# A change to a kernel

A Trainium2 kernel in raw Bass. Each change is traced through the code before it is run; then its result is given, and at the end why.

## The kernel

This version passes the check below. Parts that the changes do not touch are left out, as marked.

~~~python
from contextlib import ExitStack
import concourse.bass as bass
from concourse import mybir
F32 = mybir.dt.float32
BF16 = mybir.dt.bfloat16
ALU = mybir.AluOpType
ACT = mybir.ActivationFunctionType
AX = mybir.AxisListType.X
P = 128
D = 256
KT = D // P
TOK = 4096
EPS = 1e-5
SERIES = 1.0 / 32
# ... lines 15 to 17 left out
CT = DI // P
NS = 16
R = 16
DC = 4
T = 1024
TT = T // P
CHUNKS = 2
BATCH = 2
HALF = 512
EU = P // NS
GC = 32
JU = GC // EU
QU = P // GC
UNITS = CT * JU * QU
TU = JU * QU
PARTS = 3
# ... lines 34 to 38 left out
C_CB = C_CW + CT * DC
C_DTB = C_CB + CT
# ... lines 41 to 47 left out
    def add(self, name):
        self.held.append(self.nc.alloc_semaphore(name))
        return self.held[-1]
# ... lines 51 to 54 left out
class Chain:
    def __init__(self, eng, sem, base=0):
        self.eng, self.sem, self.base, self.n = eng, sem, base, 0
    def add(self, ins):
        ins.then_inc(self.sem, 1)
        self.n += 1
        return self.n
    def wait(self, n=None):
        self.eng.wait_ge(self.sem, self.base + (self.n if n is None else n))
    def link(self, ins):
        self.add(ins)
        self.wait()
def first_norm(nc, x, r0):
    TG = 8
    NG = TOK // P // TG
    xv = x.rearrange("(g i p) d -> g p i d", i=TG, p=P)
    rv = r0.rearrange("(g i p) d -> g p i d", i=TG, p=P)
    with ExitStack() as ctx:
        sb = lambda n, s, d=F32: ctx.enter_context(nc.sbuf_tensor(n, s, d))
        signals = Signals(nc)
        sem = signals.add
        xt = sb("n0_x", [P, NG, TG, D])
        st = sb("n0_stats", [P, TG, 6])
        mv = sb("n0_meanvar", [P, NG, TG, 2])
        ve = sb("n0_vareps", [P, NG, TG])
        half = sb("n0_minushalf", [P, TG])
        rs = sb("n0_rstd", [P, NG, TG])
# ... lines 82 to 88 left out
        with nc.Block() as block:
# ... lines 90 to 98 left out
            def _(dve):
                own = Chain(dve, s_v)
                for g in range(NG):
                    dve.wait_ge(s_ld[g], 16)
                    first = own.n
# ... lines 104 to 126 left out
def second_norm(nc, x, r, out, norm_in):
    TG = 8
    NG = TOK // P // TG
    xv = x.rearrange("(g i p) d -> g p i d", i=TG, p=P)
    rv = r.rearrange("(g i p) d -> g p i d", i=TG, p=P)
    ov = out.rearrange("(g i p) d -> g p i d", i=TG, p=P)
    with ExitStack() as ctx:
        sb = lambda n, s, d=F32: ctx.enter_context(nc.sbuf_tensor("n1_" + n, s, d))
# ... lines 135 to 137 left out
        xt = sb("x", [P, NG, TG, D])
        rt = sb("r", [P, NG, TG, D])
        st = sb("stats", [P, TG, 6])
        mv = sb("meanvar", [P, NG, TG, 2])
        ve = sb("vareps", [P, NG, TG])
        half = sb("minushalf", [P, TG])
        rs = sb("rstd", [P, NG, TG])
# ... lines 145 to 147 left out
        with nc.Block() as block:
# ... lines 149 to 159 left out
            def _(dve):
                own = Chain(dve, s_v)
                dve.wait_ge(s_w, 16)
                for g in range(NG):
                    first = own.n
# ... lines 165 to 183 left out
            def _(pool):
# ... lines 185 to 187 left out
                for g in range(NG):
# ... lines 189 to 191 left out
                    pool.tensor_tensor(xt[:, g], xt[:, g], wb[:, 1:2].to_broadcast([P, TG, D]), ALU.add)\
                        .then_inc(s_xb, 1)
        signals.clear()
def mamba(nc, r, packs, dtw_in, consts):
    ident_in, selj_in, sely_in, selbc_in = consts
    rv = r.rearrange("(s i p) d -> s p i d", i=TT, p=P)
    stack = nc.dram_tensor("dt_u_stack", [CT, 2, PARTS * GC, QU, T], BF16, kind="Internal").ap()
    with ExitStack() as ctx:
        sb = lambda n, s, d=F32: ctx.enter_context(nc.sbuf_tensor(n, s, d))
        signals = Signals(nc)
        sem = signals.add
        W = sb("weights", [P, C_ALL])
        DTW = sb("dt_weights", [R, DI])
        ident = sb("ident", [P, P])
        selj = sb("unit_select", [PARTS * GC, JU, P], BF16)
# ... lines 207 to 213 stand in the diff
        half = sb("minushalf", [P, TT])
        rs = sb("ln_rstd", [P, TT])
        hT = sb("h_feat", [P, KT, T])
        dbl = sb("dt_B_C", [R + 2 * NS, T])
        xp = sb("conv_in", [P, CT, DC - 1 + T])
        halo = sb("conv_halo", [P, CHUNKS + 1, CT, DC - 1])
        xc = sb("conv_out", [P, CT, T])
        sz = sb("silu_z", [P, CT, T])
        brep = sb("B_rep", [P, T])
        crep = sb("C_rep", [P, T])
        stk = sb("stacks", [PARTS * GC, 2, 2, QU, T], BF16)
        small = [sb(f"small_e{k}", [P, T], mybir.dt.uint8) for k in range(2)]
        carry = sb("h_carry", [P, CHUNKS + 1, UNITS])
        H, DB, HC = 4, 4, 8
        ring = sb("ring", [P, H + DB + HC, T])
        h = ring[:, 0:H]
        dbu = ring[:, H:H + DB]
        hc = ring[:, H + DB:]
        xh = ring[:, 0:2].rearrange("p a t -> p (a t)").rearrange("p (i d) -> p i d", d=D)
        tmp = [ring[:, 7 * k:7 * k + 4] for k in range(2)]
# ... lines 234 to 241 stand in the diff
        WR = 2 * QU * 16
        STEPS = BATCH * CHUNKS
# ... lines 244 to 249 stand in the diff
                sp.dma_start(selbc[:], selbc_in).then_inc(S["const"], 16)
                with sp.Fori(0, LAYERS) as l:
                    sp.wait_ge(S["res"], l * STEPS * TT)
                    sp.sem_inc(S["sp_on"], 1)
                    sp.wait_ge(S["ygate"], l * STEPS * CT)
                    sp.dma_start(W[:], packs[l]).then_inc(S["w_ld"], 16)
                    sp.dma_start(DTW[:], dtw_in[l]).then_inc(S["w_ld"], 16)
                    with sp.Fori(0, BATCH) as b:
                        with sp.Fori(0, CHUNKS) as c:
# ... lines 259 to 265 stand in the diff
                                        sp.wait_ge(S["st_ld"], s * CT * 32)
                                        sp.sem_inc(S["sp_on"], 1)
                                        sp.wait_ge(S["u_rep"], s * UNITS)
                                        sp.sem_inc(S["sp_on"], 1)
                                    sp.wait_ge(S[name], s * CT + ct + 1)
                                    for q in range(QU):
# ... lines 272 to 320 stand in the diff
                                for k in range(DC):
                                    w = W[:, C_CW + m * DC + k:C_CW + m * DC + k + 1]
                                    if k == 0:
                                        ins = dve.tensor_scalar(xc[:, m], xp[:, m, 0:T], w,
                                                                W[:, C_CB + m:C_CB + m + 1], ALU.mult, ALU.add)
                                    else:
                                        ins = dve.scalar_tensor_tensor(xc[:, m], xp[:, m, k:k + T], w, xc[:, m],
                                                                       ALU.mult, ALU.add)
                                    if k < DC - 1:
                                        own.add(ins)
                                        own.wait()
                                    else:
# ... lines 333 to 370 stand in the diff
                            dve.sem_inc(S["dve_on"], 1)
                            def gate(ct, part):
                                if part == 0:
                                    dve.wait_ge(S["ysum"], (s * CT + ct + 1) * JU)
                                    dve.scalar_tensor_tensor(xc[:, ct], xc[:, ct], W[:, bass.ds(ct + C_DS, 1)],
                                                             flat(6, 2), ALU.mult, ALU.add).then_inc(S["ygate"], 1)
                                else:
                                    dve.wait_ge(S["ygate"], s * CT + ct + 1)
                                    dve.tensor_tensor(sz[:, ct], xc[:, ct], sz[:, ct], ALU.mult)\
                                       .then_inc(S["gated"], 1)
                            def scan_tile(ct, first):
                                n0 = (s * CT + ct) * TU
                                def inject(k):
                                    dve.wait_ge(S["u_rep"], n0 + k + 1)
# ... lines 385 to 388 left out
                                for k in range(TU):
                                    if k + 1 < TU:
                                        inject(k + 1)
                                    dve.wait_ge(S["decay"], n0 + k + 1)
                                    dve.wait_ge(S["dbu"], n0 + k + 1)
                                    dve.wait_ge(S["kept"], n0 if first and k < H else n0 + k - H + 1)
                                    dve.wait_ge(S["hc"], n0 if first and k < H else n0 + k - H + 1)
                                    dve.tensor_tensor_scan(h[:, k % H], flat(2 * (k % 2), 2), dbu[:, k % DB],
                                                           carry[:, c, bass.ds(ct * TU + k, 1)],
                                                           ALU.mult, ALU.add).then_inc(S["scan"], 1)
                                    if not first and k in (QU, QU + 1):
                                        gate(ct - 1, k - QU)
# ... lines 401 to 411 stand in the diff
                with act.Fori(0, LAYERS) as l:
                    act.wait_ge(S["w_ld"], (l + 1) * 32)
                    act.activation(A[:], W[:, C_A:C_A + UNITS], ACT.Exp).then_inc(S["A_exp"], 1)
                    act.wait_ge(S["A_rdy"], l + 1)
                    with act.Fori(0, BATCH) as b:
                        with act.Fori(0, CHUNKS) as c:
                            s = (l * BATCH + b) * CHUNKS + c
                            for hf in range(2):
                                act.wait_ge(S["tp"], s * 2 + hf + 1)
                                for kt in range(KT):
# ... lines 422 to 461 stand in the diff
                                               ACT.Copy).then_inc(S["kept"], 1)
                            def decay_tile(ct, first):
                                for k in range(TU):
                                    act.wait_ge(S["dt_rep"], (s * CT + ct) * TU + k + 1)
                                    act.activation(flat(2 * (k % 2), 2), flat(2 * (k % 2), 2), ACT.Exp,
                                                   scale=A[:, bass.ds(ct * TU + k, 1)]).then_inc(S["decay"], 1)
                                    if k >= 2:
                                        keep(ct, k - 2)
                                    elif not first:
                                        keep(ct - 1, TU + k - 2)
                            decay_tile(0, True)
                            with act.Fori(1, CT) as ct:
                                decay_tile(ct, False)
                            keep(CT - 1, TU - 2)
                            keep(CT - 1, TU - 1)
            @block.gpsimd
# ... lines 478 to 500 stand in the diff
                                    pool.wait_ge(S["scan"], (s * CT + ct) * TU + k + 1)
                                    pool.wait_ge(S["ysum"], (s * CT + ct) * JU + (0 if first and k < HC
                                                                                 else (k - HC) // QU + 1))
                                    pool.tensor_tensor(hc[:, k % HC], h[:, k % H], crep[:], ALU.mult)\
                                        .then_inc(S["hc"], 1)
# ... lines 506 to 558 stand in the diff
                                for hf in range(2):
# ... lines 560 to 565 stand in the diff
                            def rep_dt(ct, n0, k, first):
                                pe.wait_ge(S["scan"], n0 if first and k < 2 else n0 + k - 1)
                                for hf in range(2):
                                    ins = pe.matmul(flat(2 * (k % 2), 2)[:, hf * HALF:(hf + 1) * HALF], selj[:, k // QU],
                                                    stk[:, ct % 2, 0, k % QU, hf * HALF:(hf + 1) * HALF],
                                                    start=True, stop=True)
                                ins.then_inc(S["dt_rep"], 1)
                            def rep_u(ct, n0, k):
                                pe.wait_ge(S["dbu"], n0 + k)
                                for hf in range(2):
                                    ins = pe.matmul(flat(4, 2)[:, hf * HALF:(hf + 1) * HALF], selj[:, k // QU],
                                                    stk[:, ct % 2, 1, k % QU, hf * HALF:(hf + 1) * HALF],
                                                    start=True, stop=True)
                                ins.then_inc(S["u_rep"], 1)
                            def sum_states(n0, j, hf):
                                pe.wait_ge(S["hc"], n0 + QU * (j + 1))
                                for q in range(QU):
                                    ins = pe.matmul(PS[GC * q:GC * (q + 1), 6 + hf], sely[:, j],
                                                    hc[:, (QU * j + q) % HC, hf * HALF:(hf + 1) * HALF],
                                                    start=(j == 0), stop=(j == JU - 1))
                                if hf:
                                    ins.then_inc(S["ysum"], 1)
                            def states_tile(ct, first):
                                n0 = (s * CT + ct) * TU
# ... lines 590 to 612 stand in the diff
        signals.clear()
SL = 64
HD = 128
TOPK = 8
F_W1 = 0
# ... lines 618 to 623 left out
F_BV = F_B1 + 1
# ... lines 625 to 633 left out
def slots(nc, tag, x, out, pack, rows, ident_in):
# ... lines 635 to 639 left out
    with ExitStack() as ctx:
        sb = lambda n, s, d=F32: ctx.enter_context(nc.sbuf_tensor(tag + n, s, d))
        W = sb("weights", [P, F_ALL])
        RB = sb("bias_rows", [1, B_ALL])
        ident = sb("ident", [P, P])
        ones = sb("ones", [1, P])
        half = sb("minushalf", [P, TG])
# ... lines 647 to 652 left out
        st = sb("stats", [P, TG, 6])
        mv = sb("meanvar", [P, TG, 2])
        ve = sb("vareps", [P, TG])
        rs = sb("rstd", [P, TG])
        xn = [sb(f"xn{k}", [P, TG, D + 1]) for k in range(GB)]
        xnT = sb("xn_feat", [P, KT, TG * P])
        hT = sb("hidden_feat", [P, TG * P])
# ... lines 660 to 674 left out
        SVT = sb("slot_values_feat", [P, KT, P])
        SVo = sb("slot_out", [SL + 1, BATCH, D])
        yo = [sb(f"y{k}", [P, TG, D]) for k in range(GB)]
        PS = ctx.enter_context(nc.psum_tensor(tag + "psum", [P, 8, HALF], F32))
# ... lines 679 to 682 left out
        S = {n: signals.add(tag + n) for n in names}
# ... lines 684 to 686 left out
        with nc.Block() as block:
# ... lines 688 to 719 left out
                    pool.tensor_tensor(rs[:], ve[:], half[:], ALU.pow).then_inc(S["rs"], 1)
# ... lines 721 to 747 left out
                        dve.sem_inc(S["dve_on"], 1)
# ... lines 749 to 751 left out
                        dve.tensor_scalar(ve[:], mv[:, :, 1], EPS, None, ALU.add).then_inc(S["ve"], 1)
# ... lines 753 to 765 left out
                        dve.sem_inc(S["dve_on"], 1)
# ... lines 767 to 769 left out
                        dve.sem_inc(S["dve_on"], 1)
# ... lines 771 to 813 left out
            def _(act):
# ... lines 815 to 848 left out
                for kt in range(KT):
                    act.activation(SVT[:, kt], PS[:, 5, kt * P:(kt + 1) * P], ACT.Identity,
                                   bias=W[:, F_BV + kt:F_BV + kt + 1]).then_inc(S["SVT"], 1)
# ... lines 852 to 890 left out
                        pe.sem_inc(S["pe_on"], 1)
# ... lines 892 to 953 left out
WIN = 64
# ... lines 955 to 961 left out
A_BK = A_BQ + KT
A_HM = A_BK + KT
# ... lines 964 to 966 left out
def attention(nc, x, out, pack, mask_in, ident_in, identb_in):
    TG = 4
    C = TG * P
    NC_ = TOK // BATCH // C
# ... lines 971 to 975 left out
    with ExitStack() as ctx:
        sb = lambda n, s, d=F32: ctx.enter_context(nc.sbuf_tensor("a_" + n, s, d))
        W = sb("weights", [P, A_ALL])
        ident = sb("ident", [P, P])
        identb = sb("ident_bf16", [P, P], BF16)
        mask = sb("masks", [P, NC_, P], BF16)
        half = sb("minushalf", [P, TG])
        xg = sb("x", [P, 2, TG, D])
        xb = sb("x_bias", [P, 2, TG, D])
        st = sb("stats", [P, TG, 6])
        mv = sb("meanvar", [P, TG, 2])
        ve = sb("vareps", [P, TG])
        rs = sb("rstd", [P, TG])
        xn = sb("xn", [P, TG, D])
        xnT = sb("xn_feat", [P, KT, WIN + C])
        xh = sb("xn_halo", [P, NC_ + 1, KT, WIN])
# ... lines 992 to 996 left out
        pr = sb("probs", [P, 3, 4, P])
# ... lines 998 to 1002 left out
        PS = ctx.enter_context(nc.psum_tensor("a_psum", [P, 8, HALF], F32))
# ... lines 1004 to 1006 left out
        S = {n: signals.add("a_" + n) for n in names}
# ... lines 1008 to 1043 left out
                    pool.tensor_tensor(rs[:], ve[:], half[:], ALU.pow).then_inc(S["rs"], 1)
# ... lines 1045 to 1064 left out
                    dve.sem_inc(S["dve_on"], 1)
# ... lines 1066 to 1068 left out
                    dve.tensor_scalar(ve[:], mv[:, :, 1], EPS, None, ALU.add).then_inc(S["ve"], 1)
# ... lines 1070 to 1076 left out
                    dve.sem_inc(S["dve_on"], 1)
# ... lines 1078 to 1097 left out
                    def add(j):
                        n = s * TG + j + 1
                        dve.wait_ge(S["o_mm"], n)
                        dve.wait_ge(S["xb"], s + 1)
                        dve.tensor_tensor(yo[:, k, j], PS[:, 7, 0:D], xb[:, k, j], ALU.add).then_inc(S["o"], 1)
# ... lines 1103 to 1242 left out
                    def project(j):
                        n = s * TG + j + 1
                        pe.wait_ge(S["yT"], n)
                        pe.wait_ge(S["o"], n - 1)
                        for kt in range(KT):
                            ins = pe.matmul(PS[:, 7, 0:D], yT[:, j % 2, kt], W[:, A_P + kt * D:A_P + (kt + 1) * D],
                                            start=(kt == 0), stop=(kt == KT - 1))
                        ins.then_inc(S["o_mm"], 1)
# ... lines 1251 to 1299 left out
    return np.stack(packs), np.stack([w.T for w in f("dt_proj_w")]), unit_select, state_sum, bc_select
# ... lines 1301 to 1318 left out
    first = inner.copy()
# ... lines 1320 to 1332 left out
    ident = np.eye(P, dtype=np.float32)
# ... lines 1334 to 1346 left out
~~~

## The check

Each version is built for the chip and then run in the instruction-level simulator with its race detector on. The run must end, and the outputs must be finite and agree with the reference within bounds. A version can fail by a data race, a semaphore race, a deadlock, NaN or inf, wrong values, a read of memory that it has not written, or a refusal by the build. The simulator fills memory that was never written with NaN and refuses most reads of bytes that still belong to an earlier tile.

## Change 1, to the kernel above

~~~diff
--- before.py
+++ after.py
@@ -207,7 +207,7 @@
         sely = sb("state_sum", [P, JU, GC])
         selbc = sb("bc_select", [R + 2 * NS, 2, P])
         A = sb("A", [P, UNITS])
-        xt = sb("x_tok", [P, TT, D])
+        xt = sb("x_tok", [P, CHUNKS, TT, D])
         st = sb("ln_stats", [P, TT, 6])
         mv = sb("ln_meanvar", [P, TT, 2])
         ve = sb("ln_vareps", [P, TT])
@@ -234,8 +234,8 @@
         prt = [ring[:, 7 * k + 4:7 * k + 7].bitcast(BF16).rearrange("p a (b t) -> p (a b) t", t=T) for k in range(2)]
         PS = ctx.enter_context(nc.psum_tensor("psum", [P, 8, HALF], F32))
         flat = lambda a, n: PS[:, a:a + n].rearrange("p a t -> p (a t)")
-        names = ("const w_ld x_ld st_ld r_st half A_exp A_rdy zero gated dve dve_on pool_on pe_on sp_on ve rs xh tp hT "
-                 "in_mm xp sz conv xc dbl_mm dbl bc_mm bc dt_mm abs relu exp ln ser0 ser1 ser2 ser3 small log1p dt dt_hi dt_r "
+        names = ("const w_ld x_ld st_ld r_st half A_exp A_rdy zero gated stats dve dve_on pool_on pe_on sp_on ve rs xh tp hT "
+                 "x_mm z_mm xp sz conv xc dbl_mm dbl bc_mm bc dt_mm abs relu exp ln ser0 ser1 ser2 ser3 small log1p dt dt_hi dt_r "
                  "dt_mid dt_parts u u_hi u_r u_mid u_parts dt_rep u_rep decay dbu scan kept hc ysum ygate o_mm res").split()
         S = {n: sem("m_" + n) for n in names}
         st_wr = [sem(f"m_stacks_written{ct}") for ct in range(CT)]
@@ -244,6 +244,7 @@
         with nc.Block() as block:
             @block.sync
             def _(sp):
+                sp.dma_start(xt[:, 0], rv[0]).then_inc(S["x_ld"], 16)
                 sp.dma_start(ident[:], ident_in).then_inc(S["const"], 16)
                 sp.dma_start(selj[:], selj_in).then_inc(S["const"], 16)
                 sp.dma_start(sely[:], sely_in).then_inc(S["const"], 16)
@@ -259,7 +260,8 @@
                             bc_ = b * CHUNKS + c
                             s = l * STEPS + bc_
                             sp.wait_ge(S["r_st"], s * 16)
-                            sp.dma_start(xt[:], rv[bc_]).then_inc(S["x_ld"], 16)
+                            sp.wait_ge(S["x_ld"], (s + 1) * 16)
+                            sp.dma_start(xt[:, (c + 1) % CHUNKS], rv[(bc_ + 1) % STEPS]).then_inc(S["x_ld"], 16)
                             for ct in range(CT):
                                 for te, name in ((0, "dt_parts"), (1, "u_parts")):
                                     if ct == 0 and te == 0:
@@ -272,49 +274,54 @@
                                         src = prt[ct % 2][GC * q:GC * q + GC, PARTS * te:PARTS * te + PARTS]
                                         dst = stack[ct, te, :, q].rearrange("(a c) t -> c a t", c=GC)
                                         sp.dma_start(dst, src).then_inc(st_wr[ct], 16)
-                            for ct in range(CT):
+                                if ct == 1:
+                                    sp.wait_ge(st_wr[0], (s + 1) * WR)
+                                    for te2 in range(2):
+                                        sp.dma_start(stk[:, 0, te2], stack[0, te2]).then_inc(S["st_ld"], 16)
+                            for ct in range(1, CT):
                                 sp.wait_ge(st_wr[ct], (s + 1) * WR)
-                            for te in range(2):
-                                sp.dma_start(stk[:, 0, te], stack[0, te]).then_inc(S["st_ld"], 16)
                             with sp.Fori(1, CT) as ct:
                                 sp.wait_ge(S["u_rep"], (s * CT + ct - 1) * TU + 1)
                                 for te in range(2):
                                     sp.dma_start(stk[:, ct % 2, te], stack[ct, te]).then_inc(S["st_ld"], 16)
                             sp.wait_ge(S["res"], (s + 1) * TT)
-                            sp.dma_start(rv[bc_], xt[:]).then_inc(S["r_st"], 16)
+                            sp.dma_start(rv[bc_], xt[:, c]).then_inc(S["r_st"], 16)
                 sp.wait_ge(S["r_st"], LAYERS * STEPS * 16)
             @block.vector
             def _(dve):
                 for a in (halo, carry):
                     dve.memset(a[:], 0.0).then_inc(S["zero"], 1)
+                def stats(s, buf):
+                    own = Chain(dve, S["stats"], s * 2 * TT)
+                    dve.wait_ge(S["x_ld"], (s + 1) * 16)
+                    dve.sem_inc(S["dve_on"], 1)
+                    for i in range(TT):
+                        own.add(dve.bn_stats(st[:, i], xt[:, buf, i]))
+                    own.wait()
+                    dve.sem_inc(S["dve_on"], 1)
+                    for i in range(TT):
+                        own.add(dve.bn_aggr(mv[:, i], st[:, i]))
+                    own.wait()
+                    dve.tensor_scalar(ve[:], mv[:, :, 1], EPS, None, ALU.add).then_inc(S["ve"], 1)
+                def normalise(s, buf):
+                    dve.wait_ge(S["rs"], s + 1)
+                    dve.wait_ge(S["kept"], s * UNITS)
+                    dve.wait_ge(S["hc"], s * UNITS)
+                    for i in range(TT):
+                        dve.tensor_scalar(xh[:, i], xt[:, buf, i], mv[:, i, 0:1], rs[:, i:i + 1],
+                                          ALU.subtract, ALU.mult).then_inc(S["xh"], 1)
+                stats(0, 0)
+                normalise(0, 0)
                 with dve.Fori(0, LAYERS) as l:
                     dve.wait_ge(S["A_exp"], l + 1)
                     dve.tensor_scalar(A[:], A[:], -1.0, None, ALU.mult).then_inc(S["A_rdy"], 1)
                     with dve.Fori(0, BATCH) as b:
                         with dve.Fori(0, CHUNKS) as c:
                             s = (l * BATCH + b) * CHUNKS + c
-                            PRE = TT * 2 + 2 + CT * (DC - 1)
+                            PRE = 2 + CT * (DC - 1)
                             own = Chain(dve, S["dve"], s * PRE)
-                            dve.wait_ge(S["x_ld"], (s + 1) * 16)
-                            for i in range(TT):
-                                own.add(dve.bn_stats(st[:, i], xt[:, i]))
-                            for i in range(TT):
-                                if i == 0:
-                                    own.wait()
-                                    dve.sem_inc(S["dve_on"], 1)
-                                own.add(dve.bn_aggr(mv[:, i], st[:, i]))
-                            own.wait()
-                            dve.tensor_scalar(ve[:], mv[:, :, 1], EPS, None, ALU.add).then_inc(S["ve"], 1)
-                            dve.wait_ge(S["rs"], s + 1)
-                            dve.wait_ge(S["kept"], s * UNITS)
-                            dve.wait_ge(S["hc"], s * UNITS)
-                            for i in range(TT):
-                                dve.tensor_scalar(xh[:, i], xt[:, i], mv[:, i, 0:1], rs[:, i:i + 1],
-                                                  ALU.subtract, ALU.mult).then_inc(S["xh"], 1)
                             own.add(dve.tensor_copy(xp[:, :, 0:DC - 1], halo[:, c]))
                             for m in range(CT):
-                                dve.wait_ge(S["in_mm"], s * 2 * CT + m + 1)
-                                dve.tensor_copy(xp[:, m, DC - 1:], flat(4 + 2 * (m % 2), 2)).then_inc(S["xp"], 1)
                                 dve.wait_ge(S["xp"], s * CT + m + 1)
                                 if m == 0:
                                     own.wait()
@@ -333,38 +340,41 @@
                                         ins.then_inc(S["conv"], 1)
                             own.add(dve.tensor_copy(halo[:, 1], xp[:, :, T:]))
                             assert own.n == PRE
-                            for ct in range(CT):
-                                a, m, e, ll = (tmp[ct % 2][:, i] for i in range(4))
-                                pr = prt[ct % 2]
-                                n = s * CT + ct + 1
-                                dve.wait_ge(S["dt_mm"], n)
-                                dve.wait_ge(S["abs"], n)
-                                if ct >= 2:
-                                    dve.wait_ge(st_wr[ct - 2], (s + 1) * WR)
-                                dve.tensor_scalar(m, flat(2 * (ct % 2), 2), W[:, C_DTB + ct:C_DTB + ct + 1], 0.0,
-                                                  ALU.add, ALU.max).then_inc(S["relu"], 1)
-                                dve.wait_ge(S["exp"], n)
-                                dve.tensor_scalar(a, e, -1.0 / 4, 1.0 / 3, ALU.mult, ALU.add).then_inc(S["ser0"], 1)
-                                dve.tensor_scalar(small[ct % 2][:], e, SERIES, None, ALU.is_lt).then_inc(S["small"], 1)
-                                dve.wait_ge(S["ser1"], n)
-                                dve.scalar_tensor_tensor(a, a, -0.5, e, ALU.add, ALU.mult).then_inc(S["ser2"], 1)
-                                dve.wait_ge(S["ser2"], n)
-                                dve.scalar_tensor_tensor(a, a, 1.0, e, ALU.add, ALU.mult).then_inc(S["ser3"], 1)
-                                dve.wait_ge(S["ser3"], n)
-                                dve.wait_ge(S["small"], n)
-                                dve.wait_ge(S["ln"], n)
-                                dve.sem_inc(S["dve_on"], 1)
-                                dve.copy_predicated(ll, small[ct % 2][:], a).then_inc(S["log1p"], 1)
-                                dve.wait_ge(S["log1p"], n)
-                                dve.wait_ge(S["relu"], n)
-                                dve.tensor_tensor(m, ll, m, ALU.add).then_inc(S["dt"], 1)
-                                dve.wait_ge(S["dt"], n)
-                                dve.wait_ge(S["xc"], n)
-                                dve.tensor_tensor(e, m, xc[:, ct], ALU.mult).then_inc(S["u"], 1)
-                                dve.wait_ge(S["u_hi"], n)
-                                dve.tensor_tensor(ll, e, pr[:, 3], ALU.subtract).then_inc(S["u_r"], 1)
-                                dve.wait_ge(S["u_mid"], n)
-                                dve.tensor_tensor(pr[:, 5], ll, pr[:, 4], ALU.subtract).then_inc(S["u_parts"], 1)
+                            for pair in range(0, CT, 2):
+                                two = [(ct, s * CT + ct + 1, *(tmp[ct % 2][:, i] for i in range(4)), prt[ct % 2])
+                                       for ct in (pair, pair + 1)]
+                                for ct, n, a, m, e, ll, pr in two:
+                                    dve.wait_ge(S["exp"], n)
+                                    dve.tensor_scalar(a, e, -1.0 / 4, 1.0 / 3, ALU.mult, ALU.add)\
+                                       .then_inc(S["ser0"], 1)
+                                    dve.tensor_scalar(small[ct % 2][:], e, SERIES, None, ALU.is_lt)\
+                                       .then_inc(S["small"], 1)
+                                for ct, n, a, m, e, ll, pr in two:
+                                    dve.wait_ge(S["ser1"], n)
+                                    dve.scalar_tensor_tensor(a, a, -0.5, e, ALU.add, ALU.mult).then_inc(S["ser2"], 1)
+                                for ct, n, a, m, e, ll, pr in two:
+                                    dve.wait_ge(S["ser2"], n)
+                                    dve.scalar_tensor_tensor(a, a, 1.0, e, ALU.add, ALU.mult).then_inc(S["ser3"], 1)
+                                for ct, n, a, m, e, ll, pr in two:
+                                    dve.wait_ge(S["ser3"], n)
+                                    dve.wait_ge(S["small"], n)
+                                    dve.wait_ge(S["ln"], n)
+                                    dve.sem_inc(S["dve_on"], 1)
+                                    dve.copy_predicated(ll, small[ct % 2][:], a).then_inc(S["log1p"], 1)
+                                for ct, n, a, m, e, ll, pr in two:
+                                    dve.wait_ge(S["log1p"], n)
+                                    dve.wait_ge(S["relu"], n)
+                                    dve.tensor_tensor(m, ll, m, ALU.add).then_inc(S["dt"], 1)
+                                for ct, n, a, m, e, ll, pr in two:
+                                    dve.wait_ge(S["dt"], n)
+                                    dve.wait_ge(S["xc"], n)
+                                    dve.tensor_tensor(e, m, xc[:, ct], ALU.mult).then_inc(S["u"], 1)
+                                for ct, n, a, m, e, ll, pr in two:
+                                    dve.wait_ge(S["u_hi"], n)
+                                    dve.tensor_tensor(ll, e, pr[:, 3], ALU.subtract).then_inc(S["u_r"], 1)
+                                for ct, n, a, m, e, ll, pr in two:
+                                    dve.wait_ge(S["u_mid"], n)
+                                    dve.tensor_tensor(pr[:, 5], ll, pr[:, 4], ALU.subtract).then_inc(S["u_parts"], 1)
                             dve.wait_ge(S["bc"], (s + 1) * 2)
                             for ct in range(CT):
                                 dve.wait_ge(st_wr[ct], (s + 1) * WR)
@@ -401,11 +411,14 @@
                             scan_tile(0, True)
                             with dve.Fori(1, CT) as ct:
                                 scan_tile(ct, False)
+                            stats(s + 1, (c + 1) % CHUNKS)
+                            normalise(s + 1, (c + 1) % CHUNKS)
                             gate(CT - 1, 0)
                             gate(CT - 1, 1)
                             for i in range(TT):
                                 dve.wait_ge(S["o_mm"], s * TT + i + 1)
-                                dve.tensor_tensor(xt[:, i], PS[:, i % 4, 0:D], xt[:, i], ALU.add).then_inc(S["res"], 1)
+                                dve.tensor_tensor(xt[:, c, i], PS[:, 4 + i % 4, 0:D], xt[:, c, i], ALU.add)\
+                                   .then_inc(S["res"], 1)
             @block.scalar
             def _(act):
                 act.wait_ge(S["const"], 64)
@@ -422,40 +435,57 @@
                                     act.activation(hT[:, kt, hf * HALF:hf * HALF + HALF], PS[:, 2 * hf + kt], ACT.Identity,
                                                    bias=W[:, C_LNB + kt:C_LNB + kt + 1],
                                                    scale=W[:, C_LNW + kt:C_LNW + kt + 1]).then_inc(S["hT"], 1)
+                            def conv_in(m):
+                                act.wait_ge(S["x_mm"], s * CT + m + 1)
+                                act.activation(xp[:, m, DC - 1:], flat(4 + 2 * (m % 2), 2), ACT.Copy)\
+                                   .then_inc(S["xp"], 1)
+                            conv_in(0)
+                            conv_in(1)
                             for m in range(CT):
+                                act.wait_ge(S["z_mm"], s * CT + m + 1)
+                                act.activation(sz[:, m], flat(2 * (m % 2), 2), ACT.Silu).then_inc(S["sz"], 1)
                                 act.wait_ge(S["conv"], s * CT + m + 1)
                                 act.activation(xc[:, m], xc[:, m], ACT.Silu).then_inc(S["xc"], 1)
-                            for m in range(CT):
-                                act.wait_ge(S["in_mm"], s * 2 * CT + CT + m + 1)
-                                act.activation(sz[:, m], flat(4 + 2 * (m % 2), 2), ACT.Silu).then_inc(S["sz"], 1)
+                                if m + 2 < CT:
+                                    conv_in(m + 2)
                             act.wait_ge(S["dbl_mm"], s + 1)
-                            act.activation(dbl[:], PS[0:R + 2 * NS, 0:2].rearrange("p a t -> p (a t)"),
+                            act.activation(dbl[:], PS[0:R + 2 * NS, 4:6].rearrange("p a t -> p (a t)"),
                                            ACT.Copy).then_inc(S["dbl"], 1)
-                            for i, to in enumerate((brep, crep)):
-                                act.wait_ge(S["bc_mm"], s * 2 + i + 1)
-                                act.activation(to[:], flat(4 + 2 * i, 2), ACT.Copy).then_inc(S["bc"], 1)
-                            for ct in range(CT):
-                                a, m, e, ll = (tmp[ct % 2][:, i] for i in range(4))
-                                pr = prt[ct % 2]
-                                n = s * CT + ct + 1
-                                act.wait_ge(S["dt_mm"], n)
-                                if ct >= 2:
-                                    act.wait_ge(st_wr[ct - 2], (s + 1) * WR)
-                                    act.wait_ge(S["u_parts"], n - 2)
-                                act.activation(a, flat(2 * (ct % 2), 2), ACT.Abs,
-                                               bias=W[:, C_DTB + ct:C_DTB + ct + 1]).then_inc(S["abs"], 1)
-                                act.wait_ge(S["abs"], n)
-                                act.activation(e, a, ACT.Exp, scale=-1.0).then_inc(S["exp"], 1)
-                                act.wait_ge(S["exp"], n)
-                                act.activation(ll, e, ACT.Ln, bias=1.0).then_inc(S["ln"], 1)
-                                act.wait_ge(S["dt"], n)
-                                act.activation(pr[:, 0], m, ACT.Copy).then_inc(S["dt_hi"], 1)
-                                act.wait_ge(S["u"], n)
-                                act.activation(pr[:, 3], e, ACT.Copy).then_inc(S["u_hi"], 1)
-                                act.wait_ge(S["dt_r"], n)
-                                act.activation(pr[:, 1], a, ACT.Copy).then_inc(S["dt_mid"], 1)
-                                act.wait_ge(S["u_r"], n)
-                                act.activation(pr[:, 4], ll, ACT.Copy).then_inc(S["u_mid"], 1)
+                            for pair in range(0, CT, 2):
+                                two = [(ct, s * CT + ct + 1, *(tmp[ct % 2][:, i] for i in range(4)), prt[ct % 2])
+                                       for ct in (pair, pair + 1)]
+                                for ct, n, a, m, e, ll, pr in two:
+                                    dtb = W[:, C_DTB + ct:C_DTB + ct + 1]
+                                    act.wait_ge(S["dt_mm"], n)
+                                    if ct >= 2:
+                                        act.wait_ge(S["dt_parts"], n - 2)
+                                        act.wait_ge(S["u_r"], n - 2)
+                                    act.activation(a, flat(2 * (ct % 2), 2), ACT.Abs, bias=dtb).then_inc(S["abs"], 1)
+                                    act.activation(m, flat(2 * (ct % 2), 2), ACT.Relu, bias=dtb).then_inc(S["relu"], 1)
+                                    act.wait_ge(S["abs"], n)
+                                    act.activation(e, a, ACT.Exp, scale=-1.0).then_inc(S["exp"], 1)
+                                for ct, n, a, m, e, ll, pr in two:
+                                    act.wait_ge(S["exp"], n)
+                                    if ct >= 2:
+                                        act.wait_ge(S["u_parts"], n - 2)
+                                    act.activation(ll, e, ACT.Ln, bias=1.0).then_inc(S["ln"], 1)
+                                if pair == 0:
+                                    for i, to in enumerate((brep, crep)):
+                                        act.wait_ge(S["bc_mm"], s * 2 + i + 1)
+                                        act.activation(to[:], flat(6 - 2 * i, 2), ACT.Copy).then_inc(S["bc"], 1)
+                                for ct, n, a, m, e, ll, pr in two:
+                                    if ct >= 2:
+                                        act.wait_ge(st_wr[ct - 2], (s + 1) * WR)
+                                    act.wait_ge(S["dt"], n)
+                                    act.activation(pr[:, 0], m, ACT.Copy).then_inc(S["dt_hi"], 1)
+                                for ct, n, a, m, e, ll, pr in two:
+                                    act.wait_ge(S["u"], n)
+                                    act.activation(pr[:, 3], e, ACT.Copy).then_inc(S["u_hi"], 1)
+                                for ct, n, a, m, e, ll, pr in two:
+                                    act.wait_ge(S["dt_r"], n)
+                                    act.activation(pr[:, 1], a, ACT.Copy).then_inc(S["dt_mid"], 1)
+                                    act.wait_ge(S["u_r"], n)
+                                    act.activation(pr[:, 4], ll, ACT.Copy).then_inc(S["u_mid"], 1)
                             def keep(ct, k):
                                 act.wait_ge(S["scan"], (s * CT + ct) * TU + k + 1)
                                 act.activation(carry[:, 1, bass.ds(ct * TU + k, 1)], h[:, k % H, T - 1:T],
@@ -478,23 +508,27 @@
             def _(pool):
                 pool.memset(half[:], -0.5).then_inc(S["half"], 1)
                 pool.wait_ge(S["half"], 1)
+                def rstd(s):
+                    pool.wait_ge(S["ve"], s + 1)
+                    pool.tensor_tensor(rs[:], ve[:], half[:], ALU.pow).then_inc(S["rs"], 1)
+                rstd(0)
                 with pool.Fori(0, LAYERS) as l:
                     with pool.Fori(0, BATCH) as b:
                         with pool.Fori(0, CHUNKS) as c:
                             s = (l * BATCH + b) * CHUNKS + c
-                            pool.wait_ge(S["ve"], s + 1)
-                            pool.tensor_tensor(rs[:], ve[:], half[:], ALU.pow).then_inc(S["rs"], 1)
-                            for ct in range(CT):
-                                a, m, e, ll = (tmp[ct % 2][:, i] for i in range(4))
-                                pr = prt[ct % 2]
-                                n = s * CT + ct + 1
-                                pool.wait_ge(S["ser0"], n)
-                                pool.tensor_tensor(a, a, e, ALU.mult).then_inc(S["ser1"], 1)
-                                pool.wait_ge(S["dt_hi"], n)
-                                pool.tensor_tensor(a, m, pr[:, 0], ALU.subtract).then_inc(S["dt_r"], 1)
-                                pool.wait_ge(S["dt_mid"], n)
-                                pool.wait_ge(S["dt_r"], n)
-                                pool.tensor_tensor(pr[:, 2], a, pr[:, 1], ALU.subtract).then_inc(S["dt_parts"], 1)
+                            for pair in range(0, CT, 2):
+                                two = [(s * CT + ct + 1, *(tmp[ct % 2][:, i] for i in range(3)), prt[ct % 2])
+                                       for ct in (pair, pair + 1)]
+                                for n, a, m, e, pr in two:
+                                    pool.wait_ge(S["ser0"], n)
+                                    pool.tensor_tensor(a, a, e, ALU.mult).then_inc(S["ser1"], 1)
+                                for n, a, m, e, pr in two:
+                                    pool.wait_ge(S["dt_hi"], n)
+                                    pool.tensor_tensor(a, m, pr[:, 0], ALU.subtract).then_inc(S["dt_r"], 1)
+                                for n, a, m, e, pr in two:
+                                    pool.wait_ge(S["dt_mid"], n)
+                                    pool.wait_ge(S["dt_r"], n)
+                                    pool.tensor_tensor(pr[:, 2], a, pr[:, 1], ALU.subtract).then_inc(S["dt_parts"], 1)
                             pool.wait_ge(S["bc"], (s + 1) * 2)
                             def output_tile(ct, first):
                                 for k in range(TU):
@@ -506,53 +540,59 @@
                             output_tile(0, True)
                             with pool.Fori(1, CT) as ct:
                                 output_tile(ct, False)
+                            rstd(s + 1)
             @block.tensor
             def _(pe):
                 pe.wait_ge(S["const"], 64)
+                def to_features(s):
+                    for hf in range(2):
+                        for i in range(4):
+                            pe.wait_ge(S["xh"], s * TT + 4 * hf + i + 1)
+                            for kt in range(KT):
+                                ins = pe.transpose(PS[:, 2 * hf + kt, i * P:(i + 1) * P],
+                                                   xh[:, 4 * hf + i, kt * P:(kt + 1) * P], ident[:])
+                        ins.then_inc(S["tp"], 1)
+                to_features(0)
                 with pe.Fori(0, LAYERS) as l:
                     pe.wait_ge(S["w_ld"], (l + 1) * 32)
                     pe.sem_inc(S["pe_on"], 1)
                     with pe.Fori(0, BATCH) as b:
                         with pe.Fori(0, CHUNKS) as c:
                             s = (l * BATCH + b) * CHUNKS + c
-                            pe.wait_ge(S["res"], s * TT)
-                            for hf in range(2):
-                                for i in range(4):
-                                    pe.wait_ge(S["xh"], s * TT + 4 * hf + i + 1)
-                                    for kt in range(KT):
-                                        ins = pe.transpose(PS[:, 2 * hf + kt, i * P:(i + 1) * P],
-                                                           xh[:, 4 * hf + i, kt * P:(kt + 1) * P], ident[:])
-                                ins.then_inc(S["tp"], 1)
-                            pe.wait_ge(S["hT"], (s + 1) * 4)
-                            for m in range(2 * CT):
-                                if m >= 2:
-                                    k = m - 2
-                                    if k < CT:
-                                        pe.wait_ge(S["xp"], s * CT + k + 1)
-                                    else:
-                                        pe.wait_ge(S["sz"], s * CT + k - CT + 1)
+                            def project(m, bank):
                                 for hf in range(2):
                                     for kt in range(KT):
-                                        ins = pe.matmul(PS[:, 4 + 2 * (m % 2) + hf],
+                                        ins = pe.matmul(PS[:, bank + hf],
                                                         W[:, C_IN + kt * 2 * DI + m * P:C_IN + kt * 2 * DI + (m + 1) * P],
                                                         hT[:, kt, hf * HALF:(hf + 1) * HALF],
                                                         start=(kt == 0), stop=(kt == KT - 1))
-                                ins.then_inc(S["in_mm"], 1)
-                            for hf in range(2):
-                                for ct in range(CT):
-                                    pe.wait_ge(S["xc"], s * CT + ct + 1)
-                                    ins = pe.matmul(PS[0:R + 2 * NS, hf],
+                                return ins
+                            def project_x(m):
+                                if m >= 2:
+                                    pe.wait_ge(S["xp"], s * CT + m - 1)
+                                project(m, 4 + 2 * (m % 2)).then_inc(S["x_mm"], 1)
+                            def project_z(m):
+                                if m >= 2:
+                                    pe.wait_ge(S["sz"], s * CT + m - 1)
+                                project(CT + m, 2 * (m % 2)).then_inc(S["z_mm"], 1)
+                            pe.wait_ge(S["res"], s * TT)
+                            pe.wait_ge(S["hT"], (s + 1) * 4)
+                            for m in range(CT):
+                                project_x(m)
+                                if m >= 1:
+                                    project_z(m - 1)
+                            project_z(CT - 1)
+                            pe.wait_ge(S["xp"], (s + 1) * CT)
+                            for ct in range(CT):
+                                pe.wait_ge(S["xc"], s * CT + ct + 1)
+                                for hf in range(2):
+                                    ins = pe.matmul(PS[0:R + 2 * NS, 4 + hf],
                                                     W[:, C_XP + ct * (R + 2 * NS):C_XP + (ct + 1) * (R + 2 * NS)],
                                                     xc[:, ct, hf * HALF:(hf + 1) * HALF],
                                                     start=(ct == 0), stop=(ct == CT - 1))
                             ins.then_inc(S["dbl_mm"], 1)
                             pe.wait_ge(S["dbl"], s + 1)
                             pe.wait_ge(S["sz"], (s + 1) * CT)
-                            for i in range(2):
-                                for hf in range(2):
-                                    ins = pe.matmul(PS[:, 4 + 2 * i + hf], selbc[:, i], dbl[:, hf * HALF:(hf + 1) * HALF],
-                                                    start=True, stop=True)
-                                ins.then_inc(S["bc_mm"], 1)
                             for ct in range(CT):
                                 if ct >= 2:
                                     pe.wait_ge(S["relu"], s * CT + ct - 1)
@@ -560,6 +600,12 @@
                                     ins = pe.matmul(PS[:, 2 * (ct % 2) + hf], DTW[:, ct * P:(ct + 1) * P],
                                                     dbl[0:R, hf * HALF:(hf + 1) * HALF], start=True, stop=True)
                                 ins.then_inc(S["dt_mm"], 1)
+                                if ct == 1:
+                                    for i in range(2):
+                                        for hf in range(2):
+                                            ins = pe.matmul(PS[:, 6 - 2 * i + hf], selbc[:, i],
+                                                            dbl[:, hf * HALF:(hf + 1) * HALF], start=True, stop=True)
+                                        ins.then_inc(S["bc_mm"], 1)
                             pe.wait_ge(S["relu"], (s + 1) * CT)
                             pe.wait_ge(S["bc"], (s + 1) * 2)
                             pe.sem_inc(S["pe_on"], 1)
@@ -590,23 +636,25 @@
                                 pe.wait_ge(S["st_ld"], (s * CT + ct + 1) * 32)
                                 for k in range(TU):
                                     rep_u(ct, n0, k)
+                                    rep_dt(ct, n0, k, first)
                                     if k % QU >= 2 and (k > QU or not first):
                                         if k == QU + 2:
                                             pe.wait_ge(S["ygate"], s * CT + ct)
                                         j, hf = (k // QU - 1) % JU, k % QU - 2
                                         sum_states(n0 if k > QU else n0 - TU, j, hf)
-                                    rep_dt(ct, n0, k, first)
                             states_tile(0, True)
                             with pe.Fori(1, CT) as ct:
                                 states_tile(ct, False)
                             for hf in range(2):
                                 sum_states((s + 1) * UNITS - TU, JU - 1, hf)
+                            pe.wait_ge(S["scan"], (s + 1) * UNITS)
+                            to_features(s + 1)
                             pe.wait_ge(S["gated"], (s + 1) * CT)
                             for i in range(TT):
                                 if i >= 4:
                                     pe.wait_ge(S["res"], s * TT + i - 3)
                                 for ct in range(CT):
-                                    ins = pe.matmul(PS[:, i % 4, 0:D], sz[:, ct, i * P:(i + 1) * P],
+                                    ins = pe.matmul(PS[:, 4 + i % 4, 0:D], sz[:, ct, i * P:(i + 1) * P],
                                                     W[:, C_OUT + ct * D:C_OUT + (ct + 1) * D],
                                                     start=(ct == 0), stop=(ct == CT - 1))
                                 ins.then_inc(S["o_mm"], 1)
~~~

### Trace

1. Hunks in order.
- `xt` gains a `CHUNKS` axis, adding 8 KiB per partition.
- Semaphores `stats`, `x_mm`, `z_mm` replace `in_mm`.
- SP loads `xt[:, 0]` up front, then loads the next step's buffer inside each step; `stk[:, 0]` loads at `ct == 1`; the store takes `xt[:, c]`.
- DVE: `stats` and `normalise` move to before the loop and to the step's end; conv-input copies leave DVE; the dt series is paired; residual reads banks 4-7.
- ACT: `conv_in`, z Silu, Relu for `m`, paired splits, bc copies from `flat(6 - 2 * i, 2)`.
- Pool: `rstd` moved, pairs. PE: `to_features` moved, `project_x` in banks 4-7, `project_z` in 0-3, dbl in 4-5, bc after dt 1, `rep_dt` before `sum_states`, output in 4-7.

2. Space. `DI` is left out; `R = 16` and `D = 256` suggest 512, so CT=4 and UNITS=64. In bytes: W about 13440, DTW 2048, ident/selects/A 3328, xt 16384, statistics 352, hT 8192, dbl 4096, xp 16432, halo 144, xc and sz 32768, brep/crep 8192, stk 32768, small 2048, carry 768, ring 65536. Total about 206496. The Trainium skill's SBUF size table gives about 208 KiB usable, 212992, so about 6 KiB remain.

3. Is the prefetch ordered? At s=0, SP waits `x_ld` 16, then loads `xt[:, 1]` from `rv[1]`. At s=1 it waits `r_st` 16, so step 0's store from buffer 0 has ended before buffer 0 is reloaded. At s=3 it loads `rv[0]`, which step 0 stored; `r_st` 48 covers that. `sp.wait_ge(S["x_ld"], (s + 1) * 16)` leaves only one load in flight on that semaphore. On the last step the extra load is awaited by `stats(s + 1, ...)`, so it cannot outlive the block. `% CHUNKS` on a loop variable has the same form as `stk[:, ct % 2, te]`.

4. Moved statistics. `Chain(dve, S["stats"], s * 2 * TT)` counts 16 per call, and `bn_aggr` follows a wait on all eight `bn_stats`. `ve` is rewritten only after the previous `normalise` waited on `rs`, so Pool has read it. Pool rewrites `rs` after `ve` s+2, which follows the previous `xh` instructions on DVE.

5. A wait that went with the removed block: the old `own.wait()` on `S["dve"]` stood between the write of `halo[:, 1]` in one step and its read by `tensor_copy(xp[:, :, 0:DC - 1], halo[:, c])` in the next. Now nothing waits on that count before the read. Is the read-after-write open? Between the two, DVE waits on its own later instructions, such as `ser2` and the `stats` chain. VectorE's queue is strict FIFO, the Trainium skill states in "PSUM — Partial Sum Buffer", and the stale read it warns of under "VectorE: DVE Perf Modes" is removed by a semaphore or even one intervening DVE op. Dozens intervene, with waits on their completions. The same order covers ACT's new write of `xp[:, m, DC - 1:]` against the halo copy's read, since ACT has waited on later DVE results (`dt`, `scan`). The halo stays ordered.

6. Does `normalise(s + 1)` overwrite live ring rows? `xh` is `ring[:, 0:2]`, that is h slots 0 and 1. Readers are `keep` and Pool's `hc`; both are awaited at `(s+1) * UNITS`. For a cycle: Pool's hc 15 of the last tile needs ysum offset (15-8)//4+1=2, which PE gives at k=11. Pool then reaches `rstd`, whose `ve` comes from `stats` before `normalise`. PE's last `sum_states` needs only hc, and `to_features` then waits on `xh`. The gates come later on DVE and need only the sums already issued. There is no cycle.

7. Banks. `to_features` writes 0-3 after `pe.wait_ge(S["scan"], (s + 1) * UNITS)`; the scans are the last readers there. Output matmuls in 4-7 wait on `gated`, after DVE has read 4-5 (before the scans) and 6-7 (ygate). For i=4, PE waits res s*8+1, freeing bank 4. In the next step `project_x` waits res and hT; x2 waits xp 1, x3 waits xp 2. `project_z` reuses 0-3 after hT, z2 waits sz 1, z3 waits sz 2. dbl in 4-5 waits all xp; bc writes 6-7 then 4-5 after `dbl`; dt in 0-3 waits all sz. Each reuse has its reader's semaphore.

8. Projection order as a hang question. PE: x0,x1,z0,x2,z1,x3,z2,z3. ACT: conv_in 0, 1; sz0; xc0; conv_in 2; sz1; xc1; conv_in 3; sz2; xc2; sz3; xc3. x2 needs conv_in 0; z2 needs sz0; conv 0 on DVE needs xp 1. Each wait points backwards.

9. Paired dt section, ct=0,1. `relu` now comes from ACT, and DVE's `dt` still waits on it. The bc copies sit between Ln and `dt_hi`; PE issues bc after dt_mm 1 with no further wait. `i=0` is banks 6-7 on both sides. For ct=2: `a` and `m` are rewritten after `dt_parts` n-2 and `u_r` n-2, which follow Pool's last read of `a` and DVE's of `e` and `m`; `ll` waits `u_parts` n-2. `pr` rows 0 and 3 wait `st_wr[0]`; rows 2 and 5 follow `dt_mid` and `u_mid`, so the DMA has finished reading. SP's extra wait on `st_wr[0]` at ct=1 needs only transfers already issued.

10. In the first pass, do `a` and the other tmp rows collide with old data? ACT writes after dt_mm; PE had by then finished transposing `xh` and reading hc. Rows 4 to 7 (dbu) were last read by scans PE waited for.

11. `rep_dt` before `sum_states`. rep_dt(k) waits on scan k-2, which needs hc k-6, whose ysum demand is (k-14)//4+1. For k=15 that is 1, given at k=7; for k=0 of a later tile, hc 10 of the previous tile needs 1. At k=6 the scan-4 wait precedes gate 0, whose sums were issued at k=3. No wait names a later sum. `stk` for tile ct is reloaded after `u_rep` of tile ct-1's first unit, which PE issues after every read of tile ct-2. `stk[:, 0]` early: its previous reader is tile CT-2 of the prior step, long finished, and stack rewrites wait `st_ld`.

12. Operands: Relu and the `conv_in`, dbl and bc copies on ACT read PSUM and write fp32 SBUF; Pool touches only SBUF; DVE's `PS[:, 4 + i % 4, 0:D]` is one PSUM input. `PRE = 2 + CT * (DC - 1)` matches 1+12+1.

13. Weighing: no fault was found. The riskiest new access is `normalise(s + 1)` writing `xh` over h slots, closed by its `kept` and `hc` waits; next is the halo read, closed by DVE's waits on its own later instructions together with in-order DVE completion. The remaining doubt lies in how strictly the detector treats that same-engine order, and in unseen lines. The forecast is a pass.

Verdict before the run: it passes the check (chance of passing: 85 in 100).

### Result

The version passed the check.

## Why change 1 passed

A near version deadlocked:

~~~text
DeadlockException: Deadlock detected!
simulate(): machine quiescent with 9 timeline(s) still parked — deadlock:
  The program has branches, so an instruction said to be still to come may never run.
  Core 0: DVE is stuck at I-1397 (RegisterAlu, just before kernel.py:311): m_rs (Sem117) is 8 and must be >= 9. Everything found on this core that adds to it has run; PL I-2110 (TensorTensor, kernel.py:516) is the last in program order.
  Core 0: PL is stuck at I-3054 (EventSemaphore): barrier_Pool_Activation_PE_DVE_SP_gather (Sem96) is 1 and must be >= 4. SP I-3051 (Drain) would add 1, but comes 9 instructions after I-6981, where SP is stuck; 58 more instructions would add to it.
[cut]
~~~

From that version to this one:

~~~diff
--- before.py
+++ after.py
@@ -509,10 +509,12 @@
                 pool.memset(half[:], -0.5).then_inc(S["half"], 1)
                 pool.wait_ge(S["half"], 1)
+                def rstd(s):
+                    pool.wait_ge(S["ve"], s + 1)
+                    pool.tensor_tensor(rs[:], ve[:], half[:], ALU.pow).then_inc(S["rs"], 1)
+                rstd(0)
                 with pool.Fori(0, LAYERS) as l:
                     with pool.Fori(0, BATCH) as b:
                         with pool.Fori(0, CHUNKS) as c:
                             s = (l * BATCH + b) * CHUNKS + c
-                            pool.wait_ge(S["ve"], s + 1)
-                            pool.tensor_tensor(rs[:], ve[:], half[:], ALU.pow).then_inc(S["rs"], 1)
                             for pair in range(0, CT, 2):
                                 two = [(s * CT + ct + 1, *(tmp[ct % 2][:, i] for i in range(3)), prt[ct % 2])
@@ -539,4 +541,5 @@
                             with pool.Fori(1, CT) as ct:
                                 output_tile(ct, False)
+                            rstd(s + 1)
             @block.tensor
             def _(pe):
~~~

The near version breaks at the count of `rs`. DVE now calls `normalise(0, 0)` before the loops and `normalise(s + 1, (c + 1) % CHUNKS)` once per step, and each call begins with `dve.wait_ge(S["rs"], s + 1)`. N steps therefore make N+1 waits, the last one for N+1. Pool matches this with `rstd(0)` before its loops and `rstd(s + 1)` after the output tiles of each step, which is N+1 increments.

The near version kept the `ALU.pow` instruction only inside the loop, so it made N. Its message fits: `m_rs` is 8 and must be at least 9, everything that adds to it has run, and PL already stands at the closing barrier. Eight is then the number of steps. `LAYERS` is not printed, but with four steps per layer it must be 2. In that version each earlier wait was met by the `ALU.pow` at the head of Pool's next trip (the first trip's, for `normalise(0, 0)`); only the final prefetch had none.

The deciding rule comes from the code and the message: a wait needs as many increments as it names. Placement matters too. `rstd(s + 1)` follows the last `hc` of its step, and `stats` raises `ve` before `normalise` waits, so no cycle forms.

On a chip. No chip run of this version is shown, and a pass in the simulator leaves that open.

The trace in hindsight. The forecast was right. Step 6 comes nearest to the deciding point: it shows that Pool reaches `rstd` and that its `ve` comes first, so there is no cycle. It does not count increments against waits over the whole run (nine each here), and that count is what the near version fails. Step 4 gives the order around `ve` and `rs`, again without totals.

Recounted and correct: 206496 bytes in step 2, the `ysum` offset 2 given at k=11 in step 6, offset 1 at k=7 in step 11, and `PRE` as 1+12+1. Step 2 rests on a guessed `DI` and a left-out `C_ALL`. The pass settles step 13's doubt about the halo read for the detector only.

To carry over. When a software prefetch moves one stage ahead of a loop and also runs it at each trip's end, count the waits and increments of every engine in that handshake, the extra call included, and check that the last wait has a producer.
